# Masked multi-head cross-attention with output projection, residual and layer normalisation

A Trainium2 kernel in raw Bass, and a series of changes to it. Each change is traced through the code, then its result is given.

Five engine programs each walk the batches through `slots`: some slots written out, a `Fori` loop of `UNROLL` slots, and a written-out tail. The sync engine loads `x` and the context and stores the output; the tensor engine transposes, projects, scores, weighs and projects out. The scalar engine copies out of PSUM, takes the exponentials and normalises; the vector engine rounds and splits K, takes what rounding leaves of Q, takes the row maxima, adds the residual and computes the statistics; GpSimd spreads K over heads, multiplies by the reciprocals of the sums and applies gamma and beta. Many buffers are reused by `ring` (four) or `side` (two), and counting semaphores per batch order most reuses. A scan of the mask sets `one_block`, by which every engine picks the program for the last key block alone or the one for all blocks.

## The inputs

The reference program's inputs, by name, type and shape:

~~~text
x: float32 [32, 256, 256]
ctx_1024: float32 [32, 256, 256]
mask_BxSxS2_bk1: bool [32, 256, 256]
L0_xattn_wq: float32 [256, 256]
L0_xattn_wk: float32 [256, 256]
L0_xattn_wv: float32 [256, 256]
L0_xattn_wo: float32 [256, 256]
L0_xattn_gamma: float32 [256]
L0_xattn_beta: float32 [256]
~~~

## The kernel

This version passes the check below.

~~~python
import concourse.bass as bass
from concourse import mybir
from contextlib import ExitStack
F32 = mybir.dt.float32
F32R = mybir.dt.float32r
BF16 = mybir.dt.bfloat16
U8 = mybir.dt.uint8
U16 = mybir.dt.uint16
I32 = mybir.dt.int32
ACT = mybir.ActivationFunctionType
ALU = mybir.AluOpType
AX = mybir.AxisListType
P = 128
BIG = 2.0 ** 100
EPS = 1e-5
N_CONST = 15
UNROLL = 4
class Batch:
    def __init__(self, t, c):
        self.t, self.c = t, c
        self.n = c if isinstance(t, int) and t == 0 else t * UNROLL + c
        self.ring = c % UNROLL
        self.side = c % 2
        self.round = c // UNROLL if isinstance(t, int) else t + c // UNROLL
        self.turn = c // 2 if isinstance(t, int) else t * (UNROLL // 2) + c // 2
    def __add__(self, n):
        return Batch(self.t, self.c + n)
    def __sub__(self, n):
        return Batch(self.t, self.c - n)
    def from_(self, n):
        return self.c >= n
    def exists(self, batches):
        return not isinstance(self.t, int) or self.c < batches
def build(nc, x, ctx_in, mask, wq, wk, wv, wo, gamma, beta, out):
    B, S, D = x.shape
    SK = ctx_in.shape[1]
    H, HD = 16, 16
    SCALE = float(HD) ** -0.5
    QT = S // P
    DT = D // P
    BK = 64
    ALL = SK // BK
    HG = P // HD
    NG = H // HG
    NP = H // 2
    PQ = 32
    LOOKS = 4
    HH = HG // 2
    HALF = [slice(0, BK), slice(BK, P)]
    ctx = ExitStack()
    with ctx:
        def sb(name, shape, dt=F32):
            return ctx.enter_context(nc.sbuf_tensor(name, shape, dt))
        def pb(name, shape, dt=F32):
            return ctx.enter_context(nc.psum_tensor(name, shape, dt))
        def sem(name):
            return ctx.enter_context(nc.semaphore(name))
        ident = sb("ident", [P, P])
        ident_b = sb("ident_b", [P, P], BF16)
        head_rows = sb("head_rows", [P, HG])
        head_of_key = sb("head_of_key", [P, NG, HH, BK])
        zeros = sb("zeros", [P, NG * S])
        ones_pair = sb("ones_pair", [P, PQ])
        half_neg = sb("half_neg", [P, QT])
        neg_one = sb("neg_one", [P, QT])
        wq_in = sb("wq_in", [P, DT, D])
        wk_in = sb("wk_in", [P, DT, D])
        wv_sb = sb("wv_sb", [P, DT, D])
        wo_sb = sb("wo_sb", [P, DT, D])
        gamma_sb = sb("gamma_sb", [P, D])
        beta_sb = sb("beta_sb", [P, D])
        x_in = [sb(f"x_in{n}", [P, QT, D]) for n in range(UNROLL)]
        c_in = sb("c_in", [P, UNROLL * ALL // 2, D])
        m_in = sb("m_in", [P, B * QT, SK], U8)
        mask_b = [sb(f"mask_b{n}", [P, QT, ALL, 2, BK], BF16) for n in range(2)]
        xT = sb("xT", [P, DT, S])
        cT = sb("cT", [P, DT, ALL * BK])
        q_mask = [[sb(f"q_mask{h}{n}", [P, ALL, NG, S], F32R) for n in range(2)] for h in range(2)]
        q_max = [[sb(f"q_max{h}{n}", [P, NG, S], F32R) for n in range(2)] for h in range(2)]
        q_rest = [[sb(f"q_rest{h}{n}", [P, NG, S], F32R) for n in range(2)] for h in range(2)]
        kT_hi = sb("kT_hi", [P, NG, ALL, BK], F32R)
        kT_lo = sb("kT_lo", [P, NG, ALL, BK], F32R)
        k_hi = sb("k_hi", [P, ALL, NG, HG, BK], F32R)
        k_lo = sb("k_lo", [P, ALL, NG, HG, BK], F32R)
        v_pair = sb("v_pair", [P, 2 * ALL, NP, PQ])
        row_max = sb("row_max", [P, ALL, QT * H])
        all_max = sb("all_max", [P, QT * H])
        neg_max = sb("neg_max", [P, QT, 2, BK])
        probs = sb("probs", [P, NP, S])
        sums = sb("sums", [P, NG * S])
        recips = sb("recips", [P, NG * S])
        attn_raw = sb("attn_raw", [P, NG * S])
        attn = sb("attn", [P, NG * S])
        z = [sb(f"z{n}", [P, QT, D]) for n in range(2)]
        stats = sb("stats", [P, QT, 6])
        moments = [sb(f"moments{n}", [P, QT, 2]) for n in range(2)]
        var_eps = [sb(f"var_eps{n}", [P, QT]) for n in range(2)]
        rstd = [sb(f"rstd{n}", [P, QT]) for n in range(2)]
        mu_rstd = [sb(f"mu_rstd{n}", [P, QT]) for n in range(2)]
        shift = [sb(f"shift{n}", [P, QT]) for n in range(2)]
        zn = [sb(f"zn{n}", [P, QT, D]) for n in range(2)]
        zg = sb("zg", [P, QT, D])
        y = [sb(f"y{n}", [P, QT, D]) for n in range(2)]
        least = sb("least", [P, LOOKS])
        least_row = sb("least_row", [P, 1])
        least_all = sb("least_all", [1, 1])
        one_block = sb("one_block", [1, 1], I32)
        sc = pb("sc", [P, NP * S])
        p_x = pb("p_x", [P, 512])
        p_q = pb("p_q", [P, 512])
        p_y = pb("p_y", [P, 512])
        p_k = pb("p_k", [P, 512])
        mask_ps = p_q[:, :].bitcast(BF16)
        s_const = sem("s_const")
        s_const_r = sem("s_const_r")
        s_weights = sem("s_weights")
        s_affine = sem("s_affine")
        s_mask_in = [sem(f"s_mask_in{n}") for n in range(LOOKS)]
        s_look = sem("s_look")
        s_look_turned = sem("s_look_turned")
        s_one_block = sem("s_one_block")
        s_x_loaded = [sem(f"s_x_loaded{n}") for n in range(UNROLL)]
        class Way:
            def __init__(self, name, blocks):
                def sem_(what):
                    return sem(f"{name}_{what}")
                self.KB = blocks
                self.K0 = SK - blocks * BK
                self.TILES = (blocks + 1) // 2
                self.PB = 2 * self.TILES // blocks
                self.c_loaded = [sem_(f"c_loaded{n}") for n in range(UNROLL)]
                self.mask = sem_("mask")
                self.x_turned = sem_("x_turned")
                self.c_turned = sem_("c_turned")
                self.m_turned = sem_("m_turned")
                self.x_copied = sem_("x_copied")
                self.c_copied = sem_("c_copied")
                self.m_copied = sem_("m_copied")
                self.k_proj = sem_("k_proj")
                self.q_proj = sem_("q_proj")
                self.v_proj = sem_("v_proj")
                self.k_rounded = sem_("k_rounded")
                self.k_copied = sem_("k_copied")
                self.k_hi_spread = sem_("k_hi_spread")
                self.k_lo_spread = sem_("k_lo_spread")
                self.q_rounded = sem_("q_rounded")
                self.q_copied = sem_("q_copied")
                self.q_rest = sem_("q_rest")
                self.v_copied = sem_("v_copied")
                self.max_mm = sem_("max_mm")
                self.max_red = sem_("max_red")
                self.all_max = sem_("all_max")
                self.neg_max = sem_("neg_max")
                self.max_turned = sem_("max_turned")
                self.max_copied = [sem_(f"max_copied{n}") for n in range(2)]
                self.score = [sem_(f"score{n}") for n in range(2)]
                self.exp = [sem_(f"exp{n}") for n in range(2)]
                self.sums = sem_("sums")
                self.pv = sem_("pv")
                self.sums_copied = sem_("sums_copied")
                self.pv_copied = sem_("pv_copied")
                self.recip = sem_("recip")
                self.attn = sem_("attn")
                self.out_mm = sem_("out_mm")
                self.z = sem_("z")
                self.stats = sem_("stats")
                self.moments = sem_("moments")
                self.var = sem_("var")
                self.rstd = sem_("rstd")
                self.mu_rstd = sem_("mu_rstd")
                self.shift = sem_("shift")
                self.zn = sem_("zn")
                self.zg = sem_("zg")
                self.y = sem_("y")
                self.stored = [sem_(f"stored{n}") for n in range(2)]
            def leads(self, b):
                return self.PB == 1 or b.side == 0
            def tiles(self, b):
                return (b.n if self.PB == 1 else b.turn) + 1
            def tile(self, b):
                return b.ring * self.TILES // self.PB
            def blk(self, b, kb):
                return b.side if self.PB == 2 else kb
        last_block, all_blocks = Way("last", 1), Way("all", ALL)
        block = ctx.enter_context(nc.Block())
        def slots(eng, slot):
            for i in range(UNROLL):
                slot(Batch(0, i))
            with eng.Fori(0, B // UNROLL - 2) as t:
                for u in range(UNROLL):
                    slot(Batch(t, UNROLL + u))
            for i in range(B - UNROLL, B):
                slot(Batch(0, i))
        def take_way(eng, program):
            eng.wait_ge(s_one_block, 1)
            found = eng.value_load(one_block[0:1, 0:1], min_val=0, max_val=1)
            with eng.If(found != 0):
                program(last_block)
            with eng.Else():
                program(all_blocks)
        @block.sync
        def _(sp):
            x_v = x.rearrange("b (p t) d -> b p t d", t=QT)
            o_v = out.rearrange("b (p t) d -> b p t d", t=QT)
            def load_x(b):
                sp.dma_start(x_in[b.ring][:, :, :],
                             x_v[bass.ds(b.n, 1), :, :, :].squeeze(0)).then_inc(s_x_loaded[b.ring], 16)
            for to, d in ((wq_in, wq), (wk_in, wk), (wv_sb, wv), (wo_sb, wo)):
                sp.dma_start(to[:, :, :], d.rearrange("(t p) n -> p t n", p=P)).then_inc(s_weights, 16)
            for i in range(UNROLL):
                load_x(Batch(0, i))
            def program(w):
                c_v = ctx_in.rearrange("(m n) (t p) d -> m n p t d", n=w.PB, p=P)
                def load_ctx(b):
                    if b.from_(UNROLL):
                        sp.wait_ge(w.c_turned, w.tiles(b) - UNROLL // w.PB)
                    for n in range(w.PB):
                        rows = HALF[n] if w.PB == 2 else slice(0, P)
                        sp.dma_start(c_in[rows, w.tile(b):w.tile(b) + w.TILES, :],
                                     c_v[bass.ds(w.tiles(b) - 1, 1), n, (BK if w.PB == 2 else 0):, w.K0 // P:, :]
                                     .squeeze(0)).then_inc(w.c_loaded[b.ring], 16)
                def store(b):
                    sp.wait_ge(w.y, b.n + 1)
                    sp.dma_start(o_v[bass.ds(b.n, 1), :, :, :].squeeze(0),
                                 y[b.side][:, :, :]).then_inc(w.stored[b.side], 16)
                def slot(i):
                    if w.leads(i):
                        load_ctx(i)
                    if i.from_(UNROLL):
                        sp.wait_ge(w.z, i.n - (UNROLL - 1))
                        load_x(i)
                    if i.from_(UNROLL):
                        store(i - UNROLL)
                slots(sp, slot)
                for b in range(B - UNROLL, B):
                    store(Batch(0, b))
                for n in range(2):
                    sp.wait_ge(w.stored[n], 16 * (B // 2))
            take_way(sp, program)
        @block.gpsimd
        def _(pool):
            made = [0]
            def step(ins):
                made[0] += 1
                ins.then_inc(s_const, 1)
                pool.wait_ge(s_const, made[0])
            step(pool.memset(ident[:, :], 0.0))
            step(pool.affine_select(out=ident[:, :], in_=ident[:, :], compare_op=ALU.not_equal, fill=1.0, base=0,
                                    pattern=[[-1, P]], channel_multiplier=1))
            step(pool.memset(head_rows[:, :], 1.0))
            step(pool.affine_select(out=head_rows[:, :], in_=head_rows[:, :], compare_op=ALU.is_ge, fill=0.0, base=0,
                                    pattern=[[-HD, HG]], channel_multiplier=1))
            step(pool.affine_select(out=head_rows[:, :], in_=head_rows[:, :], compare_op=ALU.is_ge, fill=0.0,
                                    base=HD - 1, pattern=[[HD, HG]], channel_multiplier=-1))
            step(pool.memset(head_of_key[:, :, :, :], 0.0))
            for half in range(2):
                v = head_of_key[(1 - half) * BK:(1 - half) * BK + H, :, :, :]
                step(pool.affine_select(out=v, in_=v, compare_op=ALU.not_equal, fill=1.0, base=-half * HH,
                                        pattern=[[-HG, NG], [-1, HH], [0, BK]], channel_multiplier=1))
            step(pool.memset(zeros[:, :], 0.0))
            step(pool.memset(ones_pair[:, :], 0.0))
            for half in range(2):
                step(pool.memset(ones_pair[half * BK:(half + 1) * BK, half * HD:(half + 1) * HD], 1.0))
            step(pool.memset(half_neg[:, :], -0.5))
            step(pool.memset(neg_one[:, :], -1.0))
            step(pool.memset(v_pair[:, :, :, :], 0.0))
            pool.wait_ge(s_affine, 32)
            def program(w):
                KB = w.KB
                def spread(b, kT, to, copied, spread_):
                    pool.wait_ge(copied, w.tiles(b))
                    if b.from_(w.PB):
                        pool.wait_ge(w.exp[1], (b.n + 1 - w.PB) * KB)
                    for kb in range(KB):
                        n = w.blk(b, kb)
                        for half in range(2):
                            r, heads = HALF[half], slice(half * HH, (half + 1) * HH)
                            last = pool.tensor_tensor(
                                to[r, n, :, heads, :],
                                kT[r, :, n, :].bitcast(F32).unsqueeze(2).to_broadcast([BK, NG, HH, BK]),
                                head_rows[r, heads].unsqueeze(1).unsqueeze(3).to_broadcast([BK, NG, HH, BK]),
                                ALU.mult)
                            if half == 1:
                                last.then_inc(spread_, 1)
                                pool.wait_ge(spread_, b.n * KB + (kb + 1))
                def spread_hi(b):
                    spread(b, kT_hi, k_hi, w.k_rounded, w.k_hi_spread)
                def spread_lo(b):
                    spread(b, kT_lo, k_lo, w.k_copied, w.k_lo_spread)
                def quotients(b):
                    pool.wait_ge(w.recip, b.n + 1)
                    if b.from_(1):
                        pool.wait_ge(w.out_mm, b.n)
                    pool.wait_ge(w.pv_copied, b.n + 1)
                    pool.tensor_tensor(attn[:, :], attn_raw[:, :], recips[:, :], ALU.mult).then_inc(w.attn, 1)
                    pool.wait_ge(w.attn, b.n + 1)
                def scales(b):
                    m = b.side
                    pool.wait_ge(w.var, b.n + 1)
                    if b.from_(2):
                        pool.wait_ge(w.zn, b.n - 1)
                    pool.tensor_tensor(rstd[m][:, :], var_eps[m][:, :], half_neg[:, :], ALU.pow).then_inc(w.rstd, 1)
                    pool.wait_ge(w.rstd, b.n + 1)
                    pool.tensor_tensor(mu_rstd[m][:, :], moments[m][:, :, 0], rstd[m][:, :],
                                       ALU.mult).then_inc(w.mu_rstd, 1)
                    pool.wait_ge(w.mu_rstd, b.n + 1)
                    pool.tensor_tensor(shift[m][:, :], mu_rstd[m][:, :], neg_one[:, :], ALU.mult).then_inc(w.shift, 1)
                    pool.wait_ge(w.shift, b.n + 1)
                def affine(b):
                    m = b.side
                    pool.wait_ge(w.zn, b.n + 1)
                    pool.tensor_tensor(zg[:, :, :], zn[m][:, :, :],
                                       gamma_sb[:, :].unsqueeze(1).to_broadcast([P, QT, D]),
                                       ALU.mult).then_inc(w.zg, 1)
                    pool.wait_ge(w.zg, b.n + 1)
                    if b.from_(2):
                        pool.wait_ge(w.stored[m], b.turn * 16)
                    pool.tensor_tensor(y[m][:, :, :], zg[:, :, :],
                                       beta_sb[:, :].unsqueeze(1).to_broadcast([P, QT, D]),
                                       ALU.add).then_inc(w.y, 1)
                spread_hi(Batch(0, 0))
                spread_lo(Batch(0, 0))
                def slot(i):
                    more = (i + 1).exists(B)
                    if more:
                        spread_hi(i + 1)
                    if i.from_(3):
                        affine(i - 3)
                    if i.from_(1):
                        quotients(i - 1)
                    if more:
                        spread_lo(i + 1)
                    if i.from_(2):
                        scales(i - 2)
                slots(pool, slot)
                affine(Batch(0, B - 3))
                quotients(Batch(0, B - 1))
                for b in range(B - 2, B):
                    scales(Batch(0, b))
                    affine(Batch(0, b))
            take_way(pool, program)
        @block.scalar
        def _(act):
            m_v = mask.rearrange("b (p t) k -> p b t k", t=QT)
            for n in range(LOOKS):
                r = slice(n * B // LOOKS, (n + 1) * B // LOOKS)
                act.dma_start(m_in[:, r.start * QT:r.stop * QT, :].rearrange("p (b t) k -> p b t k", t=QT),
                              m_v[:, r, :, :]).then_inc(s_mask_in[n], 16)
            act.dma_start(gamma_sb[:, :], gamma.partition_broadcast(P)).then_inc(s_affine, 16)
            act.dma_start(beta_sb[:, :], beta.partition_broadcast(P)).then_inc(s_affine, 16)
            for n in range(LOOKS):
                act.wait_ge(s_mask_in[n], 16)
            def program(w):
                KB = w.KB
                def mask_addend(b):
                    for t in range(QT):
                        last = act.activation(
                            mask_b[b.side][:, t, 0:KB, :, :],
                            m_in[:, bass.ds(b.n * QT + t, 1), w.K0:].squeeze(1).rearrange("p (k c) -> p k c", k=KB)
                            .unsqueeze(2).to_broadcast([P, KB, 2, BK]), ACT.Copy, scale=-BIG)
                    last.then_inc(w.mask, 1)
                def copies(b):
                    act.wait_ge(w.x_turned, b.n + 1)
                    act.activation(xT[:, :, :], p_x[:, :].rearrange("p (t s) -> p t s", t=DT),
                                   ACT.Copy).then_inc(w.x_copied, 1)
                    if w.leads(b):
                        act.wait_ge(w.c_turned, w.tiles(b))
                        act.activation(cT[:, :, 0:w.TILES * P],
                                       p_k[:, 0:DT * w.TILES * P].rearrange("p (t c) -> p t c", t=DT),
                                       ACT.Copy).then_inc(w.c_copied, 1)
                    act.wait_ge(w.m_turned, b.n + 1)
                    for half in range(2):
                        r = HALF[1 - half]
                        for g in range(NG):
                            last = act.activation(q_mask[half][b.side][r, 0:KB, g, :],
                                                  mask_ps[r, 0:KB * S].rearrange("p (k s) -> p k s", k=KB), ACT.Copy)
                    last.then_inc(w.m_copied, 1)
                def round_q(b):
                    act.wait_ge(w.q_proj, b.n + 1)
                    for half in range(2):
                        r = HALF[half]
                        for kb in range(KB):
                            last = act.activation(q_mask[half][b.side][r, kb, :, :],
                                                  p_q[r, :].rearrange("p (g s) -> p g s", g=NG), ACT.Copy)
                    last.then_inc(w.q_rounded, 1)
                def copy_q(b):
                    act.wait_ge(w.q_rounded, b.n + 1)
                    for half in range(2):
                        r = HALF[half]
                        last = act.activation(q_max[half][b.side][r, :, :],
                                              q_mask[half][b.side][r, 0, :, :].bitcast(F32), ACT.Copy)
                    last.then_inc(w.q_copied, 1)
                def max_rows(b):
                    act.wait_ge(w.max_turned, b.n + 1)
                    act.activation(q_max[0][b.side][BK:BK + H, :, :],
                                   p_x[BK:BK + H, 0:S].unsqueeze(1).to_broadcast([H, NG, S]),
                                   ACT.Copy).then_inc(w.max_copied[0], 1)
                def exps(b, kb):
                    half = NP // 2
                    for a in range(2):
                        act.wait_ge(w.score[a], b.n * KB + (kb + 1))
                        act.activation(
                            probs[:, a * half:(a + 1) * half, :],
                            sc[:, a * half * S:(a + 1) * half * S].rearrange("p (j s) -> p j s", j=half),
                            ACT.Exp, scale=SCALE).then_inc(w.exp[a], 1)
                def attn_copies(b):
                    act.wait_ge(w.sums, b.n + 1)
                    if b.from_(1):
                        act.wait_ge(w.attn, b.n)
                    act.activation(sums[:, :], p_x[:, :], ACT.Copy).then_inc(w.sums_copied, 1)
                    act.wait_ge(w.pv, (b.n + 1) * KB)
                    act.activation(attn_raw[:, :], p_k[:, :], ACT.Copy).then_inc(w.pv_copied, 1)
                def normalise(b):
                    m = b.side
                    act.wait_ge(w.shift, b.n + 1)
                    if b.from_(2):
                        act.wait_ge(w.zg, b.n - 1)
                    for t in range(QT):
                        last = act.activation(zn[m][:, t, :], z[m][:, t, :], ACT.Identity, bias=shift[m][:, t:t + 1],
                                              scale=rstd[m][:, t:t + 1])
                    last.then_inc(w.zn, 1)
                mask_addend(Batch(0, 0))
                mask_addend(Batch(0, 1))
                copies(Batch(0, 0))
                round_q(Batch(0, 0))
                copy_q(Batch(0, 0))
                def slot(i):
                    more = (i + 1).exists(B)
                    if more:
                        copies(i + 1)
                    if i.from_(3):
                        normalise(i - 3)
                    max_rows(i)
                    if more:
                        round_q(i + 1)
                    exps(i, 0)
                    if more:
                        copy_q(i + 1)
                    if (i + 2).exists(B):
                        mask_addend(i + 2)
                    for kb in range(1, KB):
                        exps(i, kb)
                    attn_copies(i)
                slots(act, slot)
                for b in range(B - 3, B):
                    normalise(Batch(0, b))
            take_way(act, program)
        @block.vector
        def _(dve):
            dve.wait_ge(s_const, N_CONST)
            dve.tensor_copy(ident_b[:, :], ident[:, :])
            for half in range(2):
                r, heads = HALF[1 - half], slice(half * HH, (half + 1) * HH)
                for n in range(ALL):
                    dve.tensor_copy(k_hi[r, n, :, heads, :],
                                    ident[r, r].unsqueeze(1).unsqueeze(2).to_broadcast([BK, NG, HH, BK]))
                    dve.tensor_copy(k_lo[r, n, :, heads, :], head_of_key[r, :, :, :])
            for n in range(2):
                for half in range(2):
                    r = HALF[1 - half]
                    dve.tensor_copy(q_max[half][n][r, :, :], zeros[r, :].rearrange("p (g s) -> p g s", g=NG))
                    dve.tensor_copy(q_rest[half][n][r, :, :],
                                    zeros[r, :].rearrange("p (g s) -> p g s", g=NG))
            last = dve.tensor_copy(neg_max[:, :, :, :], zeros[:, 0:QT * P].rearrange("p (q n c) -> p q n c", q=QT, n=2))
            last.then_inc(s_const_r, 1)
            for n in range(LOOKS):
                r = slice(n * B * QT // LOOKS, (n + 1) * B * QT // LOOKS)
                dve.wait_ge(s_mask_in[n], 16)
                dve.tensor_reduce(least[:, n:n + 1], m_in[:, r, 0:SK - BK].bitcast(U16), AX.XY,
                                  ALU.min).then_inc(s_look, 1)
            dve.wait_ge(s_look, LOOKS)
            dve.tensor_reduce(least_row[:, :], least[:, :], AX.X, ALU.min).then_inc(s_look, 1)
            dve.wait_ge(s_look_turned, 1)
            dve.tensor_reduce(least_all[:, :], p_q[0:1, 0:P], AX.X, ALU.min).then_inc(s_look, 1)
            dve.wait_ge(s_look, LOOKS + 2)
            dve.tensor_scalar(one_block[:, :], least_all[:, :], 257.0, None, ALU.is_ge).then_inc(s_one_block, 1)
            def program(w):
                KB = w.KB
                def k_copies(b):
                    dve.wait_ge(w.k_proj, w.tiles(b))
                    if b.from_(1):
                        dve.wait_ge(w.k_lo_spread, b.n * KB)
                    n = 2 * w.TILES
                    ps = p_k[:, 0:NG * n * BK].rearrange("p (g k c) -> p g k c", g=NG, k=n)
                    hi, lo = kT_hi[:, :, 0:n, :], kT_lo[:, :, 0:n, :]
                    dve.tensor_copy(hi, ps).then_inc(w.k_rounded, 1)
                    dve.wait_ge(w.k_rounded, w.tiles(b))
                    dve.tensor_tensor(lo, ps, hi.bitcast(F32), ALU.subtract).then_inc(w.k_copied, 1)
                def q_rests(b):
                    dve.wait_ge(w.q_rounded, b.n + 1)
                    for half in range(2):
                        r = HALF[half]
                        last = dve.tensor_tensor(q_rest[half][b.side][r, :, :],
                                                 p_q[r, :].rearrange("p (g s) -> p g s", g=NG),
                                                 q_mask[half][b.side][r, 0, :, :].bitcast(F32), ALU.subtract)
                    last.then_inc(w.q_rest, 1)
                def v_copies(b):
                    dve.wait_ge(w.v_proj, w.tiles(b))
                    if w.PB == 2 and b.from_(4):
                        dve.wait_ge(w.pv, b.n - 2)
                    for t in range(w.TILES):
                        for n in range(2):
                            to = b.ring + n if w.PB == 2 else b.side * ALL + 2 * t + n
                            for half in range(2):
                                last = dve.tensor_copy(
                                    v_pair[HALF[half], to, :, half * HD:(half + 1) * HD],
                                    p_y[HALF[n], t * D:(t + 1) * D]
                                    .rearrange("p (j h d) -> p j h d", h=2, d=HD)[:, :, half, :])
                    last.then_inc(w.v_copied, 1)
                def maxima(b):
                    for kb in range(KB):
                        dve.wait_ge(w.max_mm, b.n * KB + (kb + 1))
                        dve.tensor_reduce(row_max[:, kb, :], sc[:, :].rearrange("p (r c) -> p r c", c=BK), AX.X,
                                          ALU.max).then_inc(w.max_red, 1)
                    dve.wait_ge(w.max_red, (b.n + 1) * KB)
                    if KB > 1:
                        dve.tensor_reduce(all_max[:, :], row_max[:, :, :].rearrange("p k r -> p r k"), AX.X,
                                          ALU.max).then_inc(w.all_max, 1)
                        dve.wait_ge(w.all_max, b.n + 1)
                    dve.tensor_scalar(neg_max[:, :, :, 0:H],
                                      (all_max[:, :] if KB > 1 else row_max[:, 0, :])
                                      .rearrange("p (q h) -> p q h", h=H).unsqueeze(2).to_broadcast([P, QT, 2, H]),
                                      -BIG / 2, -1.0, ALU.max, ALU.mult).then_inc(w.neg_max, 1)
                def max_rows(b):
                    dve.wait_ge(w.max_turned, b.n + 1)
                    dve.tensor_copy(q_max[1][b.side][0:H, :, :],
                                    p_x[0:H, 0:S].unsqueeze(1).to_broadcast([H, NG, S])).then_inc(w.max_copied[1], 1)
                def residual(b):
                    dve.wait_ge(w.out_mm, b.n + 1)
                    if b.from_(2):
                        dve.wait_ge(w.zn, b.n - 1)
                    dve.tensor_tensor(z[b.side][:, :, :], p_y[:, :].rearrange("p (t d) -> p t d", t=QT),
                                      x_in[b.ring][:, :, :], ALU.add).then_inc(w.z, 1)
                def reciprocals(b):
                    dve.wait_ge(w.sums_copied, b.n + 1)
                    if b.from_(1):
                        dve.wait_ge(w.attn, b.n)
                    dve.reciprocal(recips[:, :], sums[:, :]).then_inc(w.recip, 1)
                def statistics(b):
                    dve.wait_ge(w.z, b.n + 1)
                    for t in range(QT):
                        last = dve.bn_stats(stats[:, t, :], z[b.side][:, t, :])
                    last.then_inc(w.stats, 1)
                def variance_waits(b):
                    dve.wait_ge(w.stats, b.n + 1)
                    if b.from_(2):
                        dve.wait_ge(w.shift, b.n - 1)
                def variance(b):
                    m = b.side
                    for t in range(QT):
                        last = dve.bn_aggr(moments[m][:, t, :], stats[:, t, :])
                    last.then_inc(w.moments, 1)
                    dve.wait_ge(w.moments, b.n + 1)
                    dve.tensor_scalar(var_eps[m][:, :], moments[m][:, :, 1], EPS, None, ALU.add).then_inc(w.var, 1)
                k_copies(Batch(0, 0))
                q_rests(Batch(0, 0))
                v_copies(Batch(0, 0))
                maxima(Batch(0, 0))
                def slot(i):
                    more = (i + 1).exists(B)
                    if more and w.leads(i + 1):
                        k_copies(i + 1)
                    max_rows(i)
                    if i.from_(2):
                        residual(i - 2)
                        statistics(i - 2)
                        variance_waits(i - 2)
                    if i.from_(1):
                        reciprocals(i - 1)
                    if i.from_(2):
                        variance(i - 2)
                    if more:
                        q_rests(i + 1)
                        if w.leads(i + 1):
                            v_copies(i + 1)
                        maxima(i + 1)
                slots(dve, slot)
                for b in (Batch(0, B - 2), Batch(0, B - 1)):
                    if b.c == B - 1:
                        reciprocals(b)
                    residual(b)
                    statistics(b)
                    variance_waits(b)
                    variance(b)
            take_way(dve, program)
        @block.tensor
        def _(pe):
            pe.wait_ge(s_const, N_CONST)
            pe.wait_ge(s_const_r, 1)
            pe.wait_ge(s_look, LOOKS + 1)
            pe.transpose(p_q[0:1, 0:P], least_row[:, :], ident[:, :]).then_inc(s_look_turned, 1)
            pe.wait_ge(s_weights, 64)
            def program(w):
                KB, TK = w.KB, w.TILES * P
                def turn(b):
                    n = b.ring
                    pe.wait_ge(s_x_loaded[n], (b.round + 1) * 16)
                    if w.leads(b):
                        pe.wait_ge(w.c_loaded[n], (b.round + 1) * (16 * w.PB))
                    pe.wait_ge(w.mask, b.n + 1)
                    if b.from_(1):
                        pe.wait_ge(w.q_rest, b.n)
                    if b.from_(2):
                        pe.wait_ge(w.sums_copied, b.n - 1)
                    for t in range(DT):
                        for q in range(QT):
                            last = pe.transpose(p_x[:, t * S + q * P:t * S + (q + 1) * P],
                                                x_in[n][:, q, t * P:(t + 1) * P], ident[:, :])
                    last.then_inc(w.x_turned, 1)
                    if w.leads(b):
                        if b.from_(2):
                            pe.wait_ge(w.pv_copied, b.n - 1)
                        for t in range(DT):
                            for k in range(w.TILES):
                                last = pe.transpose(p_k[:, t * TK + k * P:t * TK + (k + 1) * P],
                                                    c_in[:, w.tile(b) + k, t * P:(t + 1) * P], ident[:, :])
                        last.then_inc(w.c_turned, 1)
                    for kb in range(KB):
                        for q in range(QT):
                            last = pe.transpose(mask_ps[:, kb * S + q * P:kb * S + (q + 1) * P],
                                                mask_b[b.side][:, q, kb, :, :], ident_b[:, :])
                    last.then_inc(w.m_turned, 1)
                def project_k(b):
                    pe.wait_ge(w.c_copied, w.tiles(b))
                    for g in range(NG):
                        for t in range(DT):
                            last = pe.matmul(p_k[:, g * TK:(g + 1) * TK], wk_in[:, t, g * P:(g + 1) * P],
                                             cT[:, t, 0:TK], start=(t == 0), stop=(t == DT - 1))
                    last.then_inc(w.k_proj, 1)
                def project_q(b):
                    pe.wait_ge(w.m_copied, b.n + 1)
                    pe.wait_ge(w.x_copied, b.n + 1)
                    for g in range(NG):
                        for t in range(DT):
                            last = pe.matmul(p_q[:, g * S:(g + 1) * S], wq_in[:, t, g * P:(g + 1) * P], xT[:, t, :],
                                             start=(t == 0), stop=(t == DT - 1))
                    last.then_inc(w.q_proj, 1)
                def project_v(b):
                    if b.from_(3):
                        pe.wait_ge(w.z, b.n - 2)
                    for k in range(w.TILES):
                        for t in range(DT):
                            last = pe.matmul(p_y[:, k * D:(k + 1) * D], cT[:, t, k * P:(k + 1) * P], wv_sb[:, t, :],
                                             start=(t == 0), stop=(t == DT - 1))
                    last.then_inc(w.v_proj, 1)
                def max_scores(b):
                    pe.wait_ge(w.m_copied, b.n + 1)
                    pe.wait_ge(w.q_rounded, b.n + 1)
                    pe.wait_ge(w.k_hi_spread, (b.n + 1) * KB)
                    if b.from_(1):
                        pe.wait_ge(w.exp[1], b.n * KB)
                    for kb in range(KB):
                        if kb:
                            pe.wait_ge(w.max_red, b.n * KB + kb)
                        n = w.blk(b, kb)
                        for q in range(QT):
                            for g in range(NG):
                                for half in range(2):
                                    c = (q * NG + g) * HG + half * HH
                                    last = pe.matmul(sc[:, c * BK:(c + HH) * BK],
                                                     q_mask[half][b.side][:, kb, g, q * P:(q + 1) * P],
                                                     k_hi[:, n, g, half * HH:(half + 1) * HH, :],
                                                     start=True, stop=True)
                        last.then_inc(w.max_mm, 1)
                def turn_max(b):
                    pe.wait_ge(w.neg_max, b.n + 1)
                    if (b + 1).exists(B):
                        pe.wait_ge(w.x_copied, b.n + 2)
                    else:
                        pe.wait_ge(w.sums_copied, B - 1)
                    for q in range(QT):
                        last = pe.transpose(p_x[:, q * P:(q + 1) * P], neg_max[:, q, :, :], ident[:, :])
                    last.then_inc(w.max_turned, 1)
                def scores(b, kb):
                    m, n = b.side, w.blk(b, kb)
                    if kb == 0:
                        pe.wait_ge(w.max_copied[0], b.n + 1)
                        pe.wait_ge(w.max_copied[1], b.n + 1)
                        pe.wait_ge(w.k_lo_spread, (b.n + 1) * KB)
                        pe.wait_ge(w.q_copied, b.n + 1)
                        pe.wait_ge(w.q_rest, b.n + 1)
                    else:
                        pe.wait_ge(w.exp[1], b.n * KB + kb)
                    for j in range(NP):
                        to = sc[:, j * S:(j + 1) * S]
                        g, c = j // (NP // NG), j % (NP // NG)
                        half = 2 * c // HH
                        hi, lo = (k[:, n, g, 2 * c:2 * c + 2, :] for k in (k_hi, k_lo))
                        pe.matmul(to, hi, q_mask[half][m][:, kb, g, :], start=True, stop=False)
                        pe.matmul(to, hi, q_rest[half][m][:, g, :], start=False, stop=False)
                        last = pe.matmul(to, lo, q_max[half][m][:, g, :], start=False, stop=True)
                        if j % (NP // 2) == NP // 2 - 1:
                            last.then_inc(w.score[j // (NP // 2)], 1)
                def weigh(b, kb):
                    if kb == 0:
                        pe.wait_ge(w.v_copied, w.tiles(b))
                        if (b + 1).exists(B):
                            if w.leads(b + 1):
                                pe.wait_ge(w.k_copied, w.tiles(b + 1))
                            elif b.from_(1):
                                pe.wait_ge(w.pv_copied, b.n)
                        else:
                            pe.wait_ge(w.pv_copied, B - 1)
                    v = b.ring if w.PB == 2 else b.side * ALL + kb
                    for g in range(NG):
                        pe.wait_ge(w.exp[g], b.n * KB + (kb + 1))
                        for to, left in ((p_x, None), (p_k, v_pair)):
                            for c in range(NP // NG):
                                j = g * (NP // NG) + c
                                last = pe.matmul(to[c * PQ:(c + 1) * PQ, g * S:(g + 1) * S],
                                                 ones_pair[:, :] if left is None else left[:, v, j, :],
                                                 probs[:, j, :], start=(kb == 0 and g == 0), stop=(kb == KB - 1),
                                                 skip_group_check=True)
                            if left is None and g == NG - 1 and kb == KB - 1:
                                last.then_inc(w.sums, 1)
                    last.then_inc(w.pv, 1)
                def out_project(b):
                    pe.wait_ge(w.attn, b.n + 1)
                    if (b + 2).exists(B):
                        pe.wait_ge(w.v_copied, w.tiles(b + 2))
                    for q in range(QT):
                        for g in range(NG):
                            last = pe.matmul(p_y[:, q * D:(q + 1) * D], attn[:, g * S + q * P:g * S + (q + 1) * P],
                                             wo_sb[:, g, :], start=(g == 0), stop=(g == NG - 1))
                    last.then_inc(w.out_mm, 1)
                def project(b):
                    project_k(b)
                    project_q(b)
                    project_v(b)
                turn(Batch(0, 0))
                project(Batch(0, 0))
                max_scores(Batch(0, 0))
                def slot(i):
                    more = (i + 1).exists(B)
                    if more:
                        turn(i + 1)
                    if i.from_(2):
                        out_project(i - 2)
                    if more and w.leads(i + 1):
                        project_k(i + 1)
                    turn_max(i)
                    if more:
                        project_q(i + 1)
                    scores(i, 0)
                    if more and w.leads(i + 1):
                        project_v(i + 1)
                    weigh(i, 0)
                    for kb in range(1, KB):
                        scores(i, kb)
                        weigh(i, kb)
                    if more:
                        max_scores(i + 1)
                slots(pe, slot)
                out_project(Batch(0, B - 2))
                pe.wait_ge(w.z, B - 1)
                out_project(Batch(0, B - 1))
            take_way(pe, program)
_INS = ['x', 'ctx_1024', 'mask_BxSxS2_bk1', 'L0_xattn_wq', 'L0_xattn_wk', 'L0_xattn_wv', 'L0_xattn_wo',
        'L0_xattn_gamma', 'L0_xattn_beta']
def kernel(**inputs):
    import numpy as np
    import concourse.bacc as bacc
    from concourse.bass_utils import run_bass_kernel_spmd
    nc = bacc.Bacc("TRN2", target_bir_lowering=False, num_devices=1)
    arrays, args = {}, []
    for name in _INS:
        a = np.ascontiguousarray(inputs[name])
        arrays[name] = a
        args.append(nc.dram_tensor(name, a.shape, mybir.dt.from_np(a.dtype), kind="ExternalInput").ap())
    shape = inputs['x'].shape
    out = nc.dram_tensor("out", shape, F32, kind="ExternalOutput").ap()
    build(nc, *args, out)
    r = run_bass_kernel_spmd(nc, [arrays], core_ids=[0])
    return r.results[0]["out"]
~~~

## The check

Each version is built for the chip and then run in the instruction-level simulator with its race detector on. The run must end, and the outputs must be finite and agree with the reference within bounds. A version can fail by a data race (a PSUM bank conflict among them), a semaphore race, a deadlock, NaN or inf, wrong values, a read of memory that it has not written, or a refusal by the build. The simulator fills memory that was never written with NaN and refuses most reads of bytes that still belong to an earlier tile.

## Change 1, to the kernel above

~~~diff
--- before.py
+++ after.py
@@ -15,6 +15,7 @@
 EPS = 1e-5
 N_CONST = 15
 UNROLL = 4
+PEEL = 6
 class Batch:
     def __init__(self, t, c):
         self.t, self.c = t, c
@@ -184,12 +185,13 @@
         last_block, all_blocks = Way("last", 1), Way("all", ALL)
         block = ctx.enter_context(nc.Block())
         def slots(eng, slot):
-            for i in range(UNROLL):
+            loops = (B - PEEL - 2) // UNROLL
+            for i in range(PEEL):
                 slot(Batch(0, i))
-            with eng.Fori(0, B // UNROLL - 2) as t:
+            with eng.Fori(0, loops) as t:
                 for u in range(UNROLL):
-                    slot(Batch(t, UNROLL + u))
-            for i in range(B - UNROLL, B):
+                    slot(Batch(t, PEEL + u))
+            for i in range(PEEL + loops * UNROLL, B):
                 slot(Batch(0, i))
         def take_way(eng, program):
             eng.wait_ge(s_one_block, 1)
@@ -229,10 +231,10 @@
                     if i.from_(UNROLL):
                         sp.wait_ge(w.z, i.n - (UNROLL - 1))
                         load_x(i)
-                    if i.from_(UNROLL):
-                        store(i - UNROLL)
+                    if i.from_(UNROLL + 1):
+                        store(i - (UNROLL + 1))
                 slots(sp, slot)
-                for b in range(B - UNROLL, B):
+                for b in range(B - UNROLL - 1, B):
                     store(Batch(0, b))
                 for n in range(2):
                     sp.wait_ge(w.stored[n], 16 * (B // 2))
@@ -419,6 +421,10 @@
                         last = act.activation(zn[m][:, t, :], z[m][:, t, :], ACT.Identity, bias=shift[m][:, t:t + 1],
                                               scale=rstd[m][:, t:t + 1])
                     last.then_inc(w.zn, 1)
+                def store(b):
+                    act.wait_ge(w.y, b.n + 1)
+                    act.dma_start(o_v[bass.ds(b.n, 1), :, :, :].squeeze(0),
+                                  y[b.side][:, :, :]).then_inc(w.stored[b.side], 16)
                 mask_addend(Batch(0, 0))
                 mask_addend(Batch(0, 1))
                 copies(Batch(0, 0))
~~~

The change peels six slots before the loop, sizes loop and tail from PEEL, issues each sync-queue store one slot later, and defines an uncalled store in the scalar program. Two things are to be checked: whether slots visits every batch once with all look-ahead batches in the loop existing, and whether the later store leaves no circular wait among w.z, w.y and w.stored.

`loops` is (B - 8) // 4. The peel visits 0 to 5, the loop 6 to 5 + 4 * `loops`, and the tail starts at 6 + 4 * `loops`, so each batch comes once. Since 4 * `loops` is at most B - 8, the last loop slot is at most B - 3, and its deepest look-ahead, `mask_addend(i + 2)`, is at most B - 1. In the loop `c` runs from 6 to 9, so every `from_` test is true there, as it should be.

Sync slot i issues its loads and then `store(i - 5)`, which waits for `affine(i - 5)` in GpSimd slot i - 2. That slot's `spread_hi(i - 1)` needs loads only through i - 1, and the add needs the store of i - 7, from sync slot i - 2. `load_x(i)` waits for the residual of i - 4, hence for `quotients(i - 4)` behind `affine(i - 6)`, which needs the store of i - 8 from sync slot i - 3. Every wait points backwards. Slots store 0 to B - 6 and the tail the last five; the scalar `store` is never called.

Verdict: it passes the check.

Result: the version passed the check.

## Change 2, to the kernel above

~~~diff
--- before.py
+++ after.py
@@ -229,6 +229,7 @@
                     if i.from_(UNROLL):
                         sp.wait_ge(w.z, i.n - (UNROLL - 1))
                         load_x(i)
+                    load_ctx(i)
                     if i.from_(UNROLL):
                         store(i - UNROLL)
                 slots(sp, slot)
~~~

The change adds a call of load_ctx(i) to every sync slot, after the existing call that runs only when w.leads(i) holds. Two things are to be checked: whether no load writes a c_in tile while turn may be reading it, and whether the counts on w.c_loaded that turn waits for still mean that all loads of that tile have landed.

Batch 0 leads, so sync slot 0 now calls `load_ctx` twice for it. `if b.from_(UNROLL):` is false there, so neither call waits. In the `last_block` program `PB` is 2 and `TILES` is 1: each call issues one DMA to `HALF[0]` and one to `HALF[1]` of tile 0. The second call writes the same `c_in` bytes as the first, and no line between them waits for `w.c_loaded[0]`. Both go out on the sync queue, but the Trainium skill's page "DMA: Bandwidth & Descriptors" says a later descriptor may complete before an earlier one has finished writing. The two writes are unordered: a data race in the first slot. With `PB` of 1 the one whole-tile DMA is doubled likewise.

These two writes carry equal rows, so this pair alone would leave the same bytes in either order. The counts are at fault: `turn` waits for `(b.round + 1) * (16 * w.PB)`, which is 64 for batch 4, and slot 0's four loads already give 64. The count then no longer means that batch 4's loads of tile 0 have landed. That fault arises at batch 4, after the race.

Verdict: it fails with a data race.

Result: the version failed with a data race.

~~~text
RaceCondition: Single-core race (core 0)
WRITE(c_in) without proper synchronization with prior op WRITE(c_in) that updates last_c_loaded0 to 16, but this WRITE only waited on last_c_loaded0 >= 0. Both are SDMA packets (numbered per (queue, engine) ring, over the whole run, in the order their producers registered them): prior is packets on HWDGE queue of SP (qSPDynamicHW) engines 0,1,2,3,4,5,6,7,8,9,10,11,12,13,14,15 (#8 on engine 0); current is packets on HWDGE queue of SP (qSPDynamicHW) engines 0,1,2,3,4,5,6,7,8,9,10,11,12,13,14,15 (#10 on engine 0): same ring (engine 0), but no packet from #8 up to (not including) #10 carries DMB o [cut]
[cut]
~~~

## Change 3, to the kernel above

~~~diff
--- before.py
+++ after.py
@@ -201,7 +201,6 @@
         @block.sync
         def _(sp):
             x_v = x.rearrange("b (p t) d -> b p t d", t=QT)
-            o_v = out.rearrange("b (p t) d -> b p t d", t=QT)
             def load_x(b):
                 sp.dma_start(x_in[b.ring][:, :, :],
                              x_v[bass.ds(b.n, 1), :, :, :].squeeze(0)).then_inc(s_x_loaded[b.ring], 16)
@@ -229,13 +228,7 @@
                     if i.from_(UNROLL):
                         sp.wait_ge(w.z, i.n - (UNROLL - 1))
                         load_x(i)
-                    if i.from_(UNROLL):
-                        store(i - UNROLL)
                 slots(sp, slot)
-                for b in range(B - UNROLL, B):
-                    store(Batch(0, b))
-                for n in range(2):
-                    sp.wait_ge(w.stored[n], 16 * (B // 2))
             take_way(sp, program)
         @block.gpsimd
         def _(pool):
@@ -341,6 +334,7 @@
             take_way(pool, program)
         @block.scalar
         def _(act):
+            o_v = out.rearrange("b (p t) d -> b p t d", t=QT)
             m_v = mask.rearrange("b (p t) k -> p b t k", t=QT)
             for n in range(LOOKS):
                 r = slice(n * B // LOOKS, (n + 1) * B // LOOKS)
@@ -419,6 +413,10 @@
                         last = act.activation(zn[m][:, t, :], z[m][:, t, :], ACT.Identity, bias=shift[m][:, t:t + 1],
                                               scale=rstd[m][:, t:t + 1])
                     last.then_inc(w.zn, 1)
+                def store(b):
+                    act.wait_ge(w.y, b.n + 1)
+                    act.dma_start(o_v[bass.ds(b.n, 1), :, :, :].squeeze(0),
+                                  y[b.side][:, :, :]).then_inc(w.stored[b.side], 16)
                 mask_addend(Batch(0, 0))
                 mask_addend(Batch(0, 1))
                 copies(Batch(0, 0))
@@ -430,6 +428,8 @@
                         copies(i + 1)
                     if i.from_(3):
                         normalise(i - 3)
+                    if i.from_(UNROLL):
+                        store(i - UNROLL)
                     max_rows(i)
                     if more:
                         round_q(i + 1)
@@ -442,8 +442,13 @@
                         exps(i, kb)
                     attn_copies(i)
                 slots(act, slot)
+                store(Batch(0, B - UNROLL))
                 for b in range(B - 3, B):
                     normalise(Batch(0, b))
+                for b in range(B - 3, B):
+                    store(Batch(0, b))
+                for n in range(2):
+                    act.wait_ge(w.stored[n], 16 * (B // 2))
             take_way(act, program)
         @block.vector
         def _(dve):
~~~

The change moves the output stores and their final waits from the sync engine to the scalar engine, with a store after normalise in each slot from slot 4 on and the rest in the tail. Two things are to be checked: whether each w.y wait can be met without work the scalar engine issues later, and whether the tail issues each store before anything it waits for needs its w.stored count.

In scalar slot i, `store(i - UNROLL)` waits for `affine(i - 4)`, in GpSimd slot i - 1. That needs `normalise(i - 4)` and, through `spread_hi(i)`, `copies(i)` and exponentials up to batch i - 1 at most, all from scalar slot i - 1 or before. In the tail, the store of B - 4 precedes the `normalise` calls, and the store of B - 3 needs only its own `affine`. Neither place closes a circle.

Reuse of `y` rests on `if b.from_(2):` in `affine`, and `from_` tests `c`, not `n`. Loop slot u = 0 calls it with `Batch(t, 1)`, so no wait on `w.stored` exists. At t = 1 that is batch 5, writing `y[1]`. GpSimd has waited for `w.stored[1]` only up to 16, while batch 3's store raises it to 32.

On the sync queue `load_x(8)` followed that store, and batch 5's add follows `load_x(8)`; the Trainium skill's "DMA: Bandwidth & Descriptors" says a completed later descriptor in one queue of one SDMA engine implies earlier reads finished. On the scalar queue no later DMA is awaited before that add, so the add races with the store's read.

Verdict: it fails with a data race.

Result: the version failed with a data race.

~~~text
RaceCondition: Single-core race (core 0)
WRITE(y1) without proper synchronization with prior op READ(y1) that updates last_stored1 to 32, but this WRITE only waited on last_stored1 >= 16. The prior op is SDMA packets on HWDGE queue of Activation (qActDynamicHW) engines 0,1,2,3,4,5,6,7,8,9,10,11,12,13,14,15 (#9 on engine 0).
Prior Instruction I-1640 : ACT DMACopy out=[dt.float32@out_set:R[Activation_tmp_1638][[512, 128], [1, 512]], R64[Activation_bcreg1_lo:Activation_bcreg1_hi]] in=[dt.float32@y1_set:[[512, 128], [1, 512]], R64[Activation_bcreg1_lo:Activation_bcreg1_hi]] queue=qActDynamicHW mode=Copy oob_is_err=True cce_op=AluOpType.bypass single_packet=False ant_dge_precooked=True  update:S[last_stored1]+=16
[cut]
~~~
